# A change to a kernel

A Trainium2 kernel in Tile for eight cores. Each change is traced through the code before it is run; then its result is given, and at the end why.

## The inputs

From the reference program:

~~~python
kernel_name = 'mk_xattn_ffn_d1_seqx_r8_f7040b'
~~~

The reference program's inputs, by name, type and shape, before any split over the cores:

~~~text
x: bfloat16 [16, 128, 256]
ctx_2048: bfloat16 [16, 128, 256]
L0_xattn_Wq: bfloat16 [512, 256]
L0_xattn_Wk: bfloat16 [256, 64]
L0_xattn_Wv: bfloat16 [256, 64]
L0_xattn_Wsk: bfloat16 [256, 64]
L0_xattn_Wsv: bfloat16 [256, 64]
L0_xattn_Wo: bfloat16 [256, 256]
L0_ffn_w1: bfloat16 [1024, 256]
L0_ffn_w2: bfloat16 [256, 1024]
~~~

## The kernel

This version passes the check below.

~~~python
import ml_dtypes
import numpy as np
import concourse.bass as bass
import concourse.tile as tile
from concourse import mybir
ACT = mybir.ActivationFunctionType
ALU = mybir.AluOpType
ENG = mybir.EngineType
BF = mybir.dt.bfloat16
F16 = mybir.dt.float16
F32 = mybir.dt.float32
AX = mybir.AxisListType
EPS = 1e-5
MAGIC = 1536.0
NEG = -1.0e30
ALL = [list(range(8))]
def input_shard_spec():
    eight = ("core_a", "core_b", "hbm")
    return {
        "x": (eight, None, None),
        "ctx_2048": (eight, None, None),
        "L0_ffn_w1": (eight, None),
        "L0_ffn_w2": (None, eight),
    }
def _bias_table():
    kk = np.arange(32)[:, None]
    qq = np.arange(32)[None, :]
    def lane(delta, window):
        ok = (delta >= 0) & (delta < window)
        return delta, ok
    main = [lane(32 + qq - kk, 64), lane(32 + qq - kk, 32), lane(qq - kk, 64), lane(qq - kk, 32)]
    extra = [lane(qq - kk, 64), lane(qq - kk, 32), lane(64 + qq - kk, 64), lane(64 + qq - kk, 64)]
    out = np.zeros((128, 8, 3, 4, 32), np.float32)
    for h in range(32):
        slope = 2.0 ** (-8.0 * h / 32)
        for t, lanes in enumerate((main, main, extra)):
            for l, (delta, ok) in enumerate(lanes):
                r = 32 * ((l + (h // 4) % 2) % 4)
                out[r : r + 32, h // 4, t, h % 4] = np.where(ok, -slope * delta, NEG)
    return out.reshape(128, 3072).astype(ml_dtypes.bfloat16)
def kernel(tc, ins, outs):
    nc = tc.nc
    out = outs[0]
    x, ctxt = ins["x"], ins["ctx_2048"]
    bias_d = nc.inline_tensor(_bias_table(), name="bias_tab")
    ident_d = nc.inline_tensor(np.eye(128, dtype=np.float32).astype(ml_dtypes.bfloat16), name="ident_tab")
    gm = np.zeros((128, 4), np.float32)
    for p in range(128):
        gm[p, (p % 32) // 8] = 1.0 / np.sqrt(8.0)
    gmask_d = nc.inline_tensor(gm, name="gmask_tab")
    with (
        tc.sbuf_pool(name="const", bufs=1) as cp,
        tc.sbuf_pool(name="work", bufs=2) as wp,
        tc.sbuf_pool(name="pexp", bufs=8) as pp,
        tc.psum_pool(name="psum", bufs=1) as ps_pool,
    ):
        def bank(shape, dtype, name, b):
            return ps_pool.tile(shape, dtype, name=name, offset=2048 * b)
        xs = cp.tile([128, 2, 256], BF, name="xs")
        cs = cp.tile([128, 2, 256], BF, name="cs")
        wq = cp.tile([128, 4, 256], BF, name="wq")
        wk = cp.tile([128, 2, 2, 64], BF, name="wk")
        wv = cp.tile([128, 2, 2, 64], BF, name="wv")
        wo = cp.tile([128, 2, 256], BF, name="wo")
        woc = cp.tile([128, 2, 257], BF, name="woc")
        ws = cp.tile([128, 2, 256], BF, name="ws")
        bt = cp.tile([128, 8, 3, 128], BF, name="bt")
        idb = cp.tile([128, 128], BF, name="idb")
        idh = cp.tile([128, 128], F16, name="idh")
        gmask = cp.tile([128, 4], F32, name="gmask")
        mhalf = cp.tile([128, 4], F32, name="mhalf")
        ones = cp.tile([128, 128], F32, name="ones")
        warm = cp.tile([128, 512], BF, name="warm")
        dummy = cp.tile([128, 1], F32, name="dummy")
        wkx = cp.tile([128, 2, 2, 8, 4, 8], BF, name="wkx")
        vtp = [cp.tile([128, 456], BF, name=f"vt{b}") for b in range(2)]
        vt = [t[:, 0:432].rearrange("p (t h d) -> p t h d", t=6, h=8) for t in vtp]
        atc = cp.tile([128, 2, 2, 128], BF, name="atc")
        atx = [cp.tile([128, 2, 128], BF, name=f"atx{b}") for b in range(2)]
        kt = [cp.tile([128, 2, 4, 2, 32], BF, name=f"kt{b}") for b in range(2)]
        kx = [cp.tile([128, 2, 3, 128], BF, name=f"kx{b}") for b in range(2)]
        qb = [cp.tile([128, 2, 4, 128], BF, name=f"qb{b}") for b in range(2)]
        pv = [bank([128, 4, 128], F32, "pv0", 6), None]
        ss = cp.tile([128, 2], F32, name="ss")
        rs = cp.tile([128, 8, 2], F32, name="rs")
        wt_mine = cp.tile([128, 4, 128], BF, name="wt_mine")
        wt = cp.tile([128, 8, 4, 128], BF, name="wt")
        mine = [cp.tile([128, 256], BF, name=f"mine{b}") for b in range(2)]
        ev = [cp.tile([128, 8, 256], BF, name=f"ev{b}") for b in range(2)]
        irms = cp.tile([128, 2], F32, name="irms")
        rms = cp.tile([128, 2], F32, name="rms")
        V, S, G, T = nc.vector, nc.scalar, nc.gpsimd, nc.tensor
        with (
            tc.manual_schedule(engines={ENG.PE, ENG.Activation, ENG.DVE, ENG.Pool, ENG.SP}),
            tc.collective(
                replica_groups=ALL, shared_outs=[rs[:], wt[:], ev[0][:], ev[1][:]], sems=4
            ) as cc,
        ):
            sem_ss, sem_wt, sem_0, sem_1 = cc.sems
            btv = bias_d[:, :].rearrange("p (h t c) -> p h t c", h=8, t=3)
            nc.sync.dma_start(out=xs[:], in_=x.rearrange("b t d -> t b d"))
            S.dma_start(out=cs[:], in_=ctxt.rearrange("b t d -> t b d"))
            nc.sync.dma_start(out=idb[:], in_=ident_d[:, :])
            S.dma_start(out=wk[:, 0], in_=ins["L0_xattn_Wsk"].rearrange("(k p) c -> p k c", p=128))
            nc.sync.dma_start(out=wk[:, 1], in_=ins["L0_xattn_Wk"].rearrange("(k p) c -> p k c", p=128))
            nc.sync.dma_start(out=wq[:], in_=ins["L0_xattn_Wq"].rearrange("(k p) c -> p k c", p=128))
            nc.sync.dma_start(out=gmask[:], in_=gmask_d[:, :])
            nc.sync.dma_start(out=bt[:, 0:2], in_=btv[:, 0:2])
            nc.sync.dma_start(out=ws[:, 0], in_=ins["L0_ffn_w1"][:, :])
            nc.sync.dma_start(
                out=ws[:, 1].rearrange("p (k f) -> p k f", k=2),
                in_=ins["L0_ffn_w2"].rearrange("(k p) f -> p k f", p=128),
            )
            nc.sync.dma_start(out=wv[:, 0], in_=ins["L0_xattn_Wsv"].rearrange("(k p) c -> p k c", p=128))
            nc.sync.dma_start(out=wv[:, 1], in_=ins["L0_xattn_Wv"].rearrange("(k p) c -> p k c", p=128))
            nc.sync.dma_start(out=bt[:, 2:8], in_=btv[:, 2:8])
            nc.sync.dma_start(out=wo[:], in_=ins["L0_xattn_Wo"].rearrange("(k p) c -> p k c", p=128))
            V.memset(warm[:].bitcast(F32), 0.0)
            V.memset(dummy[:], 0.0)
            S.activation(out=dummy[:], in_=dummy[:], func=ACT.Exp)
            G.memset(mhalf[:, 0:2], -0.5)
            G.memset(mhalf[:, 2:4], 0.5)
            G.memset(ones[:], 1.0)
            def init_v(b):
                G.memset(vtp[b][:], 0.0)
                G.memset(vt[b][:, 0:3, :, 8:9], 1.0)
                for ty, lanes in ((3, (0, 1)), (4, (3,)), (5, (2,))):
                    for l in lanes:
                        G.memset(vt[b][32 * l : 32 * l + 32, ty, :, 8:9], 1.0)
            G.memset(kx[0][:], 0.0)
            init_v(0)
            def expand_k(s, eng):
                eng(
                    out=wkx[:, s].rearrange("p k h g d -> p (k h) g d"),
                    in_=wk[:, s].rearrange("p k (h d) -> p (k h) d", d=8).unsqueeze(2).broadcast_to([128, 16, 4, 8]),
                )
            expand_k(0, S.copy)
            def wake(n, bk):
                t = bank([128, 512], F32, f"wake{wake.n}", bk)
                wake.n += 1
                for _ in range(n):
                    T.matmul(t[:], warm[:, 0:128], warm[:], start=True, stop=True, skip_group_check=True)
            wake.n = 0
            wake(6, 2)
            mvs, ves, rstd, xn, xc = [], [], [], [], []
            for b in range(2):
                st = wp.tile([128, V.BN_STATS_DIM], F32, name=f"st{b}")
                mv = cp.tile([128, 3], F32, name=f"mv{b}")
                V.bn_stats(out=st[:], in_=xs[:, b])
                V.bn_aggr(out=mv[:, 0:2], in_=st[:])
                V.tensor_scalar(out=mv[:, 2:3], in0=mv[:, 1:2], scalar1=EPS, scalar2=None, op0=ALU.add)
                r = cp.tile([128, 1], F32, name=f"rstd{b}")
                G.tensor_tensor(out=r[:], in0=mv[:, 2:3], in1=mhalf[:, 0:1], op=ALU.pow)
                mvs.append(mv)
                rstd.append(r)
                xn.append(cp.tile([128, 256], BF, name=f"xn{b}"))
                xc.append(cp.tile([128, 256], F32, name=f"xc{b}"))
                if b == 0:
                    expand_k(1, G.tensor_copy)
            G.memset(kx[1][:], 0.0)
            init_v(1)
            tpc = bank([128, 4, 128], BF, "tpc", 4)
            for b in range(2):
                for c in range(2):
                    T.transpose(tpc[:, 2 * b + c], cs[:, b, c * 128 : c * 128 + 128], idb[:])
            S.copy(out=atc[:].rearrange("p b k t -> p (b k) t"), in_=tpc[:])
            wake(1, 2)
            def norm(b):
                V.tensor_scalar(
                    out=xn[b][:], in0=xs[:, b], scalar1=mvs[b][:, 0:1], scalar2=rstd[b][:, 0:1], op0=ALU.subtract, op1=ALU.mult
                )
                tp = bank([128, 2, 128], BF, f"tpx{b}", (5, 3)[b])
                for c in range(2):
                    T.transpose(tp[:, c], xn[b][:, c * 128 : c * 128 + 128], idb[:])
                V.tensor_copy(out=atx[b][:], in_=tp[:])
            def act(b, s, kc):
                return atc[:, b, kc] if s == 0 else atx[b][:, kc]
            kps, qps = {}, {}
            def proj_kq(b, ch):
                if b == 0 or ch == 0:
                    nch = 1 if b == 0 else 2
                    kt_ = bank([128, nch, 2, 128], F32, f"kp{b}{ch}", ((0, 4)[ch], 7)[b])
                    qt_ = bank([128, nch, 128], F32, f"qp{b}{ch}", ((1, 5)[ch], 4)[b])
                    for k in range(nch):
                        kps[b, ch + k] = kt_[:, k]
                        qps[b, ch + k] = qt_[:, k : k + 1]
                kp, qp = kps[b, ch], qps[b, ch]
                for s in range(2):
                    for kc in range(2):
                        T.matmul(
                            kp[:, s],
                            wkx[:, s, kc, 4 * ch : 4 * ch + 4].rearrange("p h g d -> p (h g d)"),
                            act(b, s, kc),
                            start=(kc == 0),
                            stop=(kc == 1),
                        )
                for kc in range(4):
                    T.matmul(
                        qp[:, 0], wq[:, kc, ch * 128 : ch * 128 + 128], act(b, kc // 2, kc % 2), start=(kc == 0), stop=(kc == 3)
                    )
            def evac_k(b, ch):
                S.copy(
                    out=kt[b][:, ch].rearrange("p c s k -> p s c k"),
                    in_=kps[b, ch].rearrange("p s (c k) -> p s c k", k=32),
                )
            def extra_k(b, chs):
                G.tensor_copy(out=kx[b][:, chs, 0, 0:64], in_=kt[b][:, chs, 0].rearrange("p h s k -> p h (s k)"))
                G.tensor_copy(out=kx[b][:, chs, 1, 96:128], in_=kt[b][:, chs, 0, 0])
                G.tensor_copy(out=kx[b][:, chs, 2, 64:96], in_=kt[b][:, chs, 1, 0])
            def evac_q(b, ch):
                V.tensor_tensor(
                    out=qb[b][:, ch],
                    in0=qps[b, ch].broadcast_to([128, 4, 128]),
                    in1=gmask[:].unsqueeze(2).broadcast_to([128, 4, 128]),
                    op=ALU.mult,
                )
            vps = {}
            def proj_v(b):
                vps[b] = vp = bank([128, 4, 64], F32, f"vp{b}", 5 - b)
                for i in range(4):
                    lanes = ((0, i), (1, i), (0, i + 1), (1, i + 1)) if i < 3 else ((0, 0), (1, 0), (0, 1), (0, 0))
                    for kc in range(2):
                        for l, (s, c) in enumerate(lanes):
                            T.matmul(
                                vp[32 * l : 32 * l + 32, i],
                                act(b, s, kc)[:, 32 * c : 32 * c + 32],
                                wv[:, s, kc],
                                start=(kc == 0),
                                stop=(kc == 1),
                                tile_position=(0, 32 * l),
                                skip_group_check=True,
                            )
            def evac_v(b):
                vp = vps[b]
                V.tensor_copy(out=vt[b][:, 0:3, :, 0:8], in_=vp[:, 0:3].rearrange("p i (h d) -> p i h d", d=8))
                for ty, l, n in ((3, 0, 2), (4, 3, 1), (5, 2, 1)):
                    r = slice(32 * l, 32 * l + 32 * n)
                    V.tensor_copy(out=vt[b][r, ty, :, 0:8], in_=vp[r, 3].rearrange("p (h d) -> p h d", d=8))
            pes = {}
            def scores(u):
                b, ch, jp = u // 4, (u // 2) % 2, u % 2
                ps = bank([128, 2, 512], F32, f"sc{u}", (2, 0)[u % 2])
                for jj in range(2):
                    hk = ch * 4 + jp * 2 + jj
                    for l in range(4):
                        k = 32 * ((l + jj) % 4)
                        src = bt[k : k + 32, hk]
                        T.matmul(
                            ps[32 * l : 32 * l + 32, jj],
                            idb[k : k + 32, k : k + 32],
                            bass.AP(src.tensor, src.offset, [src.ap[0], [128, 2], [128, 2], [1, 128]]),
                            start=True, stop=False, skip_group_check=True, tile_position=(k, 32 * l),
                        )
                for t in range(3):
                    for jj in range(2):
                        j = jp * 2 + jj
                        r = slice(32 * j, 32 * j + 32)
                        i = t + 1
                        T.matmul(
                            ps[:, jj, 128 * t : 128 * t + 128],
                            kt[b][r, ch, t : t + 2].rearrange("p c s k -> p (c s k)"),
                            qb[b][r, ch, :, 32 * i : 32 * i + 32],
                            start=False, stop=False, skip_group_check=True, tile_position=(32 * j, 0),
                        )
                for t, i in enumerate((0, 2, 3)):
                    for jj in range(2):
                        j = jp * 2 + jj
                        r = slice(32 * j, 32 * j + 32)
                        T.matmul(
                            ps[:, jj, 384:512],
                            kx[b][r, ch, t],
                            qb[b][r, ch, :, 32 * i : 32 * i + 32],
                            start=False, stop=(t == 2), skip_group_check=True, tile_position=(32 * j, 0),
                        )
                pe = pp.tile([128, 2, 4, 128], BF, name="pe")
                S.activation(
                    out=pe[:].rearrange("p a b c -> p (a b c)"), in_=ps[:].rearrange("p a b -> p (a b)"), func=ACT.Exp
                )
                pes[u] = pe
            def values(u0):
                b, ch = u0 // 4, (u0 // 2) % 2
                pvt = pv[ch]
                for t in range(6):
                    i = (1, 2, 3, 0, 2, 3)[t]
                    for j in range(4):
                        T.matmul(
                            pvt[32 * j : 32 * j + 32, i],
                            vtp[b][:, 72 * t + 36 * ch + 9 * j : 72 * t + 36 * ch + 9 * j + 32],
                            pes[u0 + j // 2][:, j % 2, min(t, 3)],
                            start=(t == 0), stop=(t == 5), skip_group_check=True, tile_position=(0, 32 * j),
                        )
            ots = {}
            heads = {}
            def heads_a(b, ch):
                tq = wp.tile([128, 16, 32], F32, name="tq")
                V.transpose(out=tq[:].rearrange("p a b -> p (a b)"), in_=pv[ch][:].rearrange("p a b -> p (a b)"))
                heads[b, ch] = [tq]
            def heads_b(b, ch):
                rc = wp.tile([128, 16, 1], F32, name="rc")
                V.reciprocal(out=rc[:], in_=heads[b, ch][0][:, :, 8:9])
                heads[b, ch].append(rc)
            def heads_c(b, ch):
                tq, rc = heads[b, ch]
                on = wp.tile([128, 16, 8], BF, name="on")
                V.tensor_tensor(out=on[:], in0=tq[:, :, 0:8], in1=rc[:].broadcast_to([128, 16, 8]), op=ALU.mult)
                heads[b, ch].append(on)
            def heads_d(b, ch):
                ot = wp.tile([128, 128], BF, name=f"ot{ch}")
                V.transpose(out=ot[:], in_=heads[b, ch][2][:].rearrange("p a b -> p (a b)"))
                ots[b, ch] = ot
            def weights_sumsq():
                sq = wp.tile([128, 256], BF, name="sq")
                for w in range(2):
                    S.activation(out=sq[:], in_=ws[:, w], func=ACT.Square, accum_out=ss[:, w : w + 1])
                inc = cc.remote_dma_broadcast_einops(rs[:], ss[:], remote_sem=sem_ss, repeat="R p f -> S p R f")
                cc.wait_inc(sem_ss, inc, acquire=[rs[:]])
            ms = cp.tile([128, 2], F32, name="ms")
            def weights_scale():
                tot = wp.tile([128, 2], F32, name="tot")
                V.tensor_reduce(out=tot[:], in_=rs[:].rearrange("p r w -> p w r"), axis=AX.X, op=ALU.add)
                tp = bank([128, 2], F32, "wtot", 4)
                T.matmul(tp[:], ones[:], tot[:], start=True, stop=True)
                V.tensor_scalar(out=ms[:], in0=tp[:], scalar1=1.0 / (1024 * 256), scalar2=EPS, op0=ALU.mult, op1=ALU.max)
                G.tensor_tensor(out=rms[:], in0=ms[:], in1=mhalf[:, 0:2], op=ALU.pow)
            wf = cp.tile([128, 4, 128], F16, name="wf")
            def weights_quant():
                for w in range(2):
                    G.tensor_scalar(
                        out=wf[:, 2 * w : 2 * w + 2].rearrange("p a b -> p (a b)"), in0=ws[:, w],
                        scalar1=rms[:, w : w + 1], scalar2=MAGIC, op0=ALU.mult, op1=ALU.add,
                    )
                G.tensor_tensor(out=irms[:], in0=ms[:], in1=mhalf[:, 2:4], op=ALU.pow)
            def weights_turn():
                wtr.append(bank([128, 4, 128], F16, "wtr", 5))
                for c in range(4):
                    T.transpose(wtr[0][:, c], wf[:, c], idh[:])
            wtr = []
            def weights_clip():
                tp = wtr[0]
                wc = wp.tile([128, 4, 128], F16, name="wc")
                V.tensor_scalar(out=wc[:], in0=tp[:], scalar1=MAGIC + 1.0, scalar2=MAGIC - 1.0, op0=ALU.min, op1=ALU.max)
                wtr.append(wc)
            def weights_share():
                wc = wtr[1]
                V.tensor_scalar(out=wt_mine[:], in0=wc[:], scalar1=-MAGIC, scalar2=None, op0=ALU.add)
                inc = cc.remote_dma_broadcast_einops(
                    wt[:].rearrange("p r c f -> p r (c f)"), wt_mine[:].rearrange("p c f -> p (c f)"),
                    remote_sem=sem_wt, repeat="R p f -> S p R f",
                )
                cc.wait_inc(sem_wt, inc, acquire=[wt[:]])
            wsum = cp.tile([128, 2], F32, name="wsum")
            def sum_wo():
                V.tensor_reduce(out=wsum[:], in_=wo[:], axis=AX.X, op=ALU.add)
            def center_wo():
                wneg = wp.tile([128, 2], F32, name="wneg")
                G.tensor_scalar(out=wneg[:], in0=wsum[:], scalar1=-1.0 / 256.0, scalar2=0.0, op0=ALU.mult, op1=ALU.add)
                for c in range(2):
                    G.tensor_scalar(
                        out=woc[:, c, 0:256], in0=wo[:, c], scalar1=wneg[:, c : c + 1], scalar2=1.0, op0=ALU.add, op1=ALU.mult
                    )
                    G.tensor_scalar(
                        out=woc[:, c, 256:257], in0=wneg[:, c : c + 1], scalar1=-1.0, scalar2=0.0, op0=ALU.mult, op1=ALU.add
                    )
            def center_x():
                for b in range(2):
                    nm = wp.tile([128, 1], F32, name="nm")
                    G.tensor_scalar(out=nm[:], in0=mvs[b][:, 0:1], scalar1=-1.0, scalar2=0.0, op0=ALU.mult, op1=ALU.add)
                    G.tensor_scalar(out=xc[b][:], in0=xs[:, b], scalar1=nm[:], scalar2=1.0, op0=ALU.add, op1=ALU.mult)
            st = [dict(), dict()]
            def project(b, bk):
                st[b]["yp"] = yp = bank([128, 257], F32, f"yp{b}", bk)
                for ch in range(2):
                    T.matmul(yp[:], ots[b, ch][:], woc[:, ch], start=(ch == 0), stop=(ch == 1))
            def residual(b):
                c = wp.tile([128, 256], F32, name="cx")
                V.tensor_tensor(out=c[:], in0=st[b]["yp"][:, 0:256], in1=xc[b][:], op=ALU.add)
                st[b]["c"] = c
            def row_max(b):
                sc = wp.tile([128, 4], F32, name="scal")
                V.tensor_reduce(out=sc[:, 0:1], in_=st[b]["c"][:], axis=AX.X, op=ALU.max, apply_absolute_value=True)
                vs = wp.tile([128, 1], F32, name="vs")
                jk = wp.tile([128, 256], BF, name="jkv")
                S.activation(out=jk[:], in_=st[b]["c"][:], func=ACT.Square, accum_out=vs[:])
                st[b].update(sc=sc, vs=vs)
            def row_scale(b):
                sc = st[b]["sc"]
                V.tensor_scalar(
                    out=sc[:, 1:2], in0=sc[:, 0:1], scalar1=float(EPS * np.sqrt(EPS)), scalar2=1.0 / 127.0, op0=ALU.max, op1=ALU.mult
                )
            def row_quant(b):
                sc = st[b]["sc"]
                V.reciprocal(out=sc[:, 2:3], in_=sc[:, 1:2])
                st[b]["uq"] = uq = wp.tile([128, 256], F16, name="uq")
                V.tensor_scalar(out=uq[:], in0=st[b]["c"][:], scalar1=sc[:, 2:3], scalar2=MAGIC, op0=ALU.mult, op1=ALU.add)
            def row_rest(b):
                sc, vs = st[b]["sc"], st[b]["vs"]
                m1 = wp.tile([128, 1], F32, name="m1")
                V.tensor_tensor(out=m1[:], in0=st[b]["yp"][:, 256:257], in1=mvs[b][:, 0:1], op=ALU.add)
                hs = wp.tile([128, 4], F32, name="hs")
                G.tensor_scalar(out=hs[:, 1:2], in0=vs[:], scalar1=1.0 / 256.0, scalar2=EPS, op0=ALU.mult, op1=ALU.add)
                G.tensor_tensor(out=hs[:, 2:3], in0=hs[:, 1:2], in1=mhalf[:, 0:1], op=ALU.pow)
                G.tensor_tensor(out=hs[:, 0:1], in0=sc[:, 1:2], in1=irms[:, 0:1], op=ALU.mult)
                G.tensor_tensor(out=hs[:, 3:4], in0=hs[:, 0:1], in1=hs[:, 2:3], op=ALU.mult)
                x1 = wp.tile([128, 256], F32, name="x1")
                G.tensor_scalar(out=x1[:], in0=st[b]["c"][:], scalar1=m1[:], scalar2=1.0, op0=ALU.add, op1=ALU.mult)
                st[b].update(x1=x1, hs=hs)
            def turn(b, bk):
                st[b]["tp"] = tp = bank([128, 2, 128], F16, f"tpu{b}", bk)
                for k in range(2):
                    T.transpose(tp[:, k], st[b]["uq"][:, k * 128 : k * 128 + 128], idh[:])
            def turn_evac(b, eng):
                st[b]["uqt"] = uqt = wp.tile([128, 2, 128], BF, name="uqt")
                if eng is V:
                    V.tensor_scalar(out=uqt[:], in0=st[b]["tp"][:], scalar1=-MAGIC, scalar2=None, op0=ALU.add)
                else:
                    S.activation(out=uqt[:], in_=st[b]["tp"][:], func=ACT.Copy, bias=-MAGIC)
            def ffn_b(b, bk):
                uqt = st[b]["uqt"]
                st[b]["hp"] = []
                for hf in range(2):
                    hp = bank([128, 512], F32, f"hp{b}{hf}", bk[hf])
                    for c in range(2):
                        T.matmul(hp[:], uqt[:, c], wt[:, 4 * hf : 4 * hf + 4, c], start=(c == 0), stop=(c == 1))
                    st[b]["hp"].append(hp)
            def gelu(b):
                hg = wp.tile([128, 1024], F32, name="hg")
                for hf in range(2):
                    S.activation(
                        out=hg[:, 512 * hf : 512 * hf + 512], in_=st[b]["hp"][hf][:], func=ACT.Gelu, scale=st[b]["hs"][:, 3:4]
                    )
                st[b]["hg"] = hg
            def absmax(b, fused):
                hg = st[b]["hg"]
                hm = wp.tile([128, 3], F32, name="hm")
                s2 = wp.tile([128, 3], F32, name="s2")
                if fused:
                    jk = wp.tile([128, 512], F32, name="jk")
                    V.tensor_tensor_reduce(
                        out=jk[:], in0=hg[:, 0:512], in1=hg[:, 512:1024], scale=1.0, scalar=EPS,
                        op0=ALU.abs_max, op1=ALU.max, accum_out=hm[:, 2:3],
                    )
                else:
                    for hf in range(2):
                        V.tensor_reduce(
                            out=hm[:, hf : hf + 1], in_=hg[:, 512 * hf : 512 * hf + 512], axis=AX.X, op=ALU.max,
                            apply_absolute_value=True,
                        )
                    V.tensor_scalar(out=hm[:, 2:3], in0=hm[:, 0:1], scalar1=hm[:, 1:2], scalar2=EPS, op0=ALU.max, op1=ALU.max)
                V.tensor_scalar(out=s2[:, 0:1], in0=hm[:, 2:3], scalar1=1.0 / 127.0, scalar2=None, op0=ALU.mult)
                V.reciprocal(out=s2[:, 1:2], in_=s2[:, 0:1])
                st[b]["s2"] = s2
            def requant(b, parts):
                hg, s2 = st[b]["hg"], st[b]["s2"]
                st[b]["hq"] = hq = wp.tile([128, 1024], F16, name="hq")
                for eng, lo, hi in parts:
                    if eng is S:
                        S.activation(out=hq[:, lo:hi], in_=hg[:, lo:hi], func=ACT.Copy, scale=s2[:, 1:2], bias=MAGIC)
                    else:
                        eng.tensor_scalar(
                            out=hq[:, lo:hi], in0=hg[:, lo:hi], scalar1=s2[:, 1:2], scalar2=MAGIC, op0=ALU.mult, op1=ALU.add
                        )
                G.tensor_tensor(out=s2[:, 2:3], in0=s2[:, 0:1], in1=irms[:, 1:2], op=ALU.mult)
            def turn_h(b, bk):
                tps = []
                for hf in range(2):
                    tp = bank([128, 4, 128], F16, f"tph{b}{hf}", bk[hf])
                    for f in range(4):
                        T.transpose(tp[:, f], st[b]["hq"][:, (4 * hf + f) * 128 : (4 * hf + f) * 128 + 128], idh[:])
                    tps.append(tp)
                st[b]["tps"] = tps
            def hq_evac(b, engs):
                st[b]["hqt"] = hqt = wp.tile([128, 8, 128], BF, name="hqt")
                for hf in range(2):
                    if engs[hf] is V:
                        V.tensor_scalar(
                            out=hqt[:, 4 * hf : 4 * hf + 4], in0=st[b]["tps"][hf][:], scalar1=-MAGIC, scalar2=None, op0=ALU.add
                        )
                    else:
                        S.activation(out=hqt[:, 4 * hf : 4 * hf + 4], in_=st[b]["tps"][hf][:], func=ACT.Copy, bias=-MAGIC)
            def ffn_c(b, bk):
                st[b]["fp"] = fp = bank([128, 256], F32, f"fp{b}", bk)
                for f in range(8):
                    T.matmul(fp[:], st[b]["hqt"][:, f], wt[:, f, 2:4], start=(f == 0), stop=(f == 7))
            def result(b):
                V.scalar_tensor_tensor(
                    out=mine[b][:], in0=st[b]["fp"][:], scalar=st[b]["s2"][:, 2:3], in1=st[b]["x1"][:], op0=ALU.mult, op1=ALU.add
                )
            ov = out.rearrange("(r b) t d -> b t r d", r=8)
            def send(b):
                sem = (sem_0, sem_1)[b]
                inc = cc.remote_dma_broadcast_einops(ev[b][:], mine[b][:], remote_sem=sem, repeat="R p f -> S p R f")
                cc.wait_inc(sem, inc, acquire=[ev[b][:]])
                nc.sync.dma_start(out=ov[b], in_=ev[b][:])
            norm(0)
            proj_kq(0, 0)
            norm(1)
            evac_k(0, 0)
            extra_k(0, slice(0, 1))
            evac_q(0, 0)
            proj_kq(0, 1)
            evac_k(0, 1)
            extra_k(0, slice(1, 2))
            evac_q(0, 1)
            weights_sumsq()
            G.tensor_copy(out=idh[:], in_=idb[:])
            scores(0)
            scores(1)
            weights_scale()
            proj_v(0)
            evac_v(0)
            weights_quant()
            scores(2)
            proj_kq(1, 0)
            proj_kq(1, 1)
            evac_k(1, 0)
            evac_k(1, 1)
            extra_k(1, slice(0, 2))
            evac_q(1, 0)
            evac_q(1, 1)
            pv[1] = bank([128, 4, 128], F32, "pv1", 7)
            scores(3)
            values(0)
            weights_turn()
            heads_a(0, 0)
            weights_clip()
            heads_b(0, 0)
            weights_share()
            heads_c(0, 0)
            sum_wo()
            heads_d(0, 0)
            center_wo()
            center_x()
            scores(4)
            scores(5)
            values(2)
            proj_v(1)
            heads_a(0, 1)
            heads_b(0, 1)
            heads_c(0, 1)
            heads_d(0, 1)
            evac_v(1)
            scores(6)
            scores(7)
            values(4)
            project(0, 4)
            residual(0)
            row_max(0)
            heads_a(1, 0)
            row_scale(0)
            heads_b(1, 0)
            row_quant(0)
            heads_c(1, 0)
            values(6)
            heads_d(1, 0)
            turn(0, 5)
            row_rest(0)
            heads_a(1, 1)
            turn_evac(0, S)
            heads_b(1, 1)
            ffn_b(0, (4, 5))
            heads_c(1, 1)
            heads_d(1, 1)
            gelu(0)
            project(1, 0)
            residual(1)
            row_max(1)
            row_scale(1)
            row_quant(1)
            row_rest(1)
            turn(1, 1)
            turn_evac(1, S)
            absmax(0, False)
            requant(0, ((G, 0, 512), (G, 512, 1024)))
            ffn_b(1, (2, 3))
            gelu(1)
            turn_h(0, (4, 5))
            hq_evac(0, (S, S))
            ffn_c(0, 6)
            absmax(1, False)
            result(0)
            send(0)
            requant(1, ((V, 0, 512), (S, 512, 1024)))
            turn_h(1, (0, 1))
            hq_evac(1, (V, S))
            ffn_c(1, 7)
            result(1)
            send(1)
~~~

## The check

Each version is built for the chip and then run in the instruction-level simulator with its race detector on. The run must end, and the outputs must be finite and agree with the reference within bounds. A version can fail by a data race, a semaphore race, a deadlock, NaN or inf, wrong values, a read of memory that it has not written, or a refusal by the build. The simulator fills memory that was never written with NaN and refuses most reads of bytes that still belong to an earlier tile. Tile gives a tile its slot at its first write; tiles of one tag take their slots in the order in which the code first writes them, while other ready work may be reordered; a deadlock over slots is found when the kernel is built.

## Change 1, to the kernel above

~~~diff
--- before.py
+++ after.py
@@ -73,14 +73,13 @@
         warm = cp.tile([128, 512], BF, name="warm")
         dummy = cp.tile([128, 1], F32, name="dummy")
         wkx = cp.tile([128, 2, 2, 8, 4, 8], BF, name="wkx")
-        vtp = [cp.tile([128, 456], BF, name=f"vt{b}") for b in range(2)]
-        vt = [t[:, 0:432].rearrange("p (t h d) -> p t h d", t=6, h=8) for t in vtp]
+        vt = [cp.tile([128, 6, 8, 32], BF, name=f"vt{b}") for b in range(2)]
         atc = cp.tile([128, 2, 2, 128], BF, name="atc")
         atx = [cp.tile([128, 2, 128], BF, name=f"atx{b}") for b in range(2)]
         kt = [cp.tile([128, 2, 4, 2, 32], BF, name=f"kt{b}") for b in range(2)]
         kx = [cp.tile([128, 2, 3, 128], BF, name=f"kx{b}") for b in range(2)]
         qb = [cp.tile([128, 2, 4, 128], BF, name=f"qb{b}") for b in range(2)]
-        pv = [bank([128, 4, 128], F32, "pv0", 6), None]
+        pv = [bank([128, 4, 2, 32], F32, "pv0", 6), None]
         ss = cp.tile([128, 2], F32, name="ss")
         rs = cp.tile([128, 8, 2], F32, name="rs")
         wt_mine = cp.tile([128, 4, 128], BF, name="wt_mine")
@@ -117,16 +116,19 @@
             nc.sync.dma_start(out=wo[:], in_=ins["L0_xattn_Wo"].rearrange("(k p) c -> p k c", p=128))
             V.memset(warm[:].bitcast(F32), 0.0)
             V.memset(dummy[:], 0.0)
+            for b in range(2):
+                V.memset(vt[b][:].rearrange("p t h d -> p (t h d)").bitcast(F32), 0.0)
             S.activation(out=dummy[:], in_=dummy[:], func=ACT.Exp)
             G.memset(mhalf[:, 0:2], -0.5)
             G.memset(mhalf[:, 2:4], 0.5)
             G.memset(ones[:], 1.0)
+            blocks = (1, 2, 3, 0, 2, 3)
+            cols = [16 * (i % 2) for i in blocks]
             def init_v(b):
-                G.memset(vtp[b][:], 0.0)
-                G.memset(vt[b][:, 0:3, :, 8:9], 1.0)
-                for ty, lanes in ((3, (0, 1)), (4, (3,)), (5, (2,))):
-                    for l in lanes:
-                        G.memset(vt[b][32 * l : 32 * l + 32, ty, :, 8:9], 1.0)
+                for ty, lo, n in ((0, 0, 4), (1, 0, 4), (2, 0, 4), (3, 0, 2), (4, 3, 1), (5, 2, 1)):
+                    for l in range(lo, lo + n) if n < 4 else (None,):
+                        r = slice(0, 128) if l is None else slice(32 * l, 32 * l + 32)
+                        G.memset(vt[b][r, ty, :, cols[ty] + 8 : cols[ty] + 9], 1.0)
             G.memset(kx[0][:], 0.0)
             init_v(0)
             def expand_k(s, eng):
@@ -232,10 +234,15 @@
                             )
             def evac_v(b):
                 vp = vps[b]
-                V.tensor_copy(out=vt[b][:, 0:3, :, 0:8], in_=vp[:, 0:3].rearrange("p i (h d) -> p i h d", d=8))
+                V.tensor_copy(
+                    out=vt[b][:, 0:3:2, :, 16:24], in_=vp[:, 0:3:2].rearrange("p i (h d) -> p i h d", d=8)
+                )
+                V.tensor_copy(out=vt[b][:, 1, :, 0:8], in_=vp[:, 1].rearrange("p (h d) -> p h d", d=8))
                 for ty, l, n in ((3, 0, 2), (4, 3, 1), (5, 2, 1)):
                     r = slice(32 * l, 32 * l + 32 * n)
-                    V.tensor_copy(out=vt[b][r, ty, :, 0:8], in_=vp[r, 3].rearrange("p (h d) -> p h d", d=8))
+                    V.tensor_copy(
+                        out=vt[b][r, ty, :, cols[ty] : cols[ty] + 8], in_=vp[r, 3].rearrange("p (h d) -> p h d", d=8)
+                    )
             pes = {}
             def scores(u):
                 b, ch, jp = u // 4, (u // 2) % 2, u % 2
@@ -281,32 +288,36 @@
                 b, ch = u0 // 4, (u0 // 2) % 2
                 pvt = pv[ch]
                 for t in range(6):
-                    i = (1, 2, 3, 0, 2, 3)[t]
                     for j in range(4):
                         T.matmul(
-                            pvt[32 * j : 32 * j + 32, i],
-                            vtp[b][:, 72 * t + 36 * ch + 9 * j : 72 * t + 36 * ch + 9 * j + 32],
-                            pes[u0 + j // 2][:, j % 2, min(t, 3)],
-                            start=(t == 0), stop=(t == 5), skip_group_check=True, tile_position=(0, 32 * j),
+                            pvt[32 * j : 32 * j + 32, :, blocks[t] // 2],
+                            vt[b][:, t, ch * 4 + j],
+                            pes[u0 + j // 2][:, j % 2, min(t, 3)].rearrange("p (g q) -> p g q", q=32),
+                            start=(t in (0, 1)), stop=(t in (3, 5)), skip_group_check=True, tile_position=(0, 32 * j),
                         )
             ots = {}
             heads = {}
             def heads_a(b, ch):
-                tq = wp.tile([128, 16, 32], F32, name="tq")
-                V.transpose(out=tq[:].rearrange("p a b -> p (a b)"), in_=pv[ch][:].rearrange("p a b -> p (a b)"))
+                tq = wp.tile([128, 4, 4, 16], F32, name="tq")
+                V.transpose(
+                    out=tq[:].rearrange("p g i d -> p (g i d)"), in_=pv[ch][:].rearrange("p g t q -> p (g t q)")
+                )
                 heads[b, ch] = [tq]
             def heads_b(b, ch):
-                rc = wp.tile([128, 16, 1], F32, name="rc")
-                V.reciprocal(out=rc[:], in_=heads[b, ch][0][:, :, 8:9])
+                rc = wp.tile([128, 4, 4, 1], F32, name="rc")
+                V.reciprocal(out=rc[:, :, :, 0], in_=heads[b, ch][0][:, :, :, 8].rearrange("p g i -> p i g"))
                 heads[b, ch].append(rc)
             def heads_c(b, ch):
                 tq, rc = heads[b, ch]
-                on = wp.tile([128, 16, 8], BF, name="on")
-                V.tensor_tensor(out=on[:], in0=tq[:, :, 0:8], in1=rc[:].broadcast_to([128, 16, 8]), op=ALU.mult)
+                on = wp.tile([128, 4, 4, 8], BF, name="on")
+                V.tensor_tensor(
+                    out=on[:], in0=tq[:, :, :, 0:8].rearrange("p g i d -> p i g d"),
+                    in1=rc[:].broadcast_to([128, 4, 4, 8]), op=ALU.mult,
+                )
                 heads[b, ch].append(on)
             def heads_d(b, ch):
                 ot = wp.tile([128, 128], BF, name=f"ot{ch}")
-                V.transpose(out=ot[:], in_=heads[b, ch][2][:].rearrange("p a b -> p (a b)"))
+                V.transpose(out=ot[:], in_=heads[b, ch][2][:].rearrange("p i g d -> p (i g d)"))
                 ots[b, ch] = ot
             def weights_sumsq():
                 sq = wp.tile([128, 256], BF, name="sq")
@@ -429,26 +440,19 @@
                         out=hg[:, 512 * hf : 512 * hf + 512], in_=st[b]["hp"][hf][:], func=ACT.Gelu, scale=st[b]["hs"][:, 3:4]
                     )
                 st[b]["hg"] = hg
-            def absmax(b, fused):
-                hg = st[b]["hg"]
-                hm = wp.tile([128, 3], F32, name="hm")
-                s2 = wp.tile([128, 3], F32, name="s2")
-                if fused:
-                    jk = wp.tile([128, 512], F32, name="jk")
-                    V.tensor_tensor_reduce(
-                        out=jk[:], in0=hg[:, 0:512], in1=hg[:, 512:1024], scale=1.0, scalar=EPS,
-                        op0=ALU.abs_max, op1=ALU.max, accum_out=hm[:, 2:3],
-                    )
-                else:
-                    for hf in range(2):
-                        V.tensor_reduce(
-                            out=hm[:, hf : hf + 1], in_=hg[:, 512 * hf : 512 * hf + 512], axis=AX.X, op=ALU.max,
-                            apply_absolute_value=True,
-                        )
-                    V.tensor_scalar(out=hm[:, 2:3], in0=hm[:, 0:1], scalar1=hm[:, 1:2], scalar2=EPS, op0=ALU.max, op1=ALU.max)
+            def absmax_a(b, hf):
+                if hf == 0:
+                    st[b]["hm"] = wp.tile([128, 3], F32, name="hm")
+                V.tensor_reduce(
+                    out=st[b]["hm"][:, hf : hf + 1], in_=st[b]["hg"][:, 512 * hf : 512 * hf + 512], axis=AX.X, op=ALU.max,
+                    apply_absolute_value=True,
+                )
+            def absmax_b(b):
+                hm = st[b]["hm"]
+                st[b]["s2"] = s2 = wp.tile([128, 3], F32, name="s2")
+                V.tensor_scalar(out=hm[:, 2:3], in0=hm[:, 0:1], scalar1=hm[:, 1:2], scalar2=EPS, op0=ALU.max, op1=ALU.max)
                 V.tensor_scalar(out=s2[:, 0:1], in0=hm[:, 2:3], scalar1=1.0 / 127.0, scalar2=None, op0=ALU.mult)
                 V.reciprocal(out=s2[:, 1:2], in_=s2[:, 0:1])
-                st[b]["s2"] = s2
             def requant(b, parts):
                 hg, s2 = st[b]["hg"], st[b]["s2"]
                 st[b]["hq"] = hq = wp.tile([128, 1024], F16, name="hq")
@@ -517,7 +521,7 @@
             extra_k(1, slice(0, 2))
             evac_q(1, 0)
             evac_q(1, 1)
-            pv[1] = bank([128, 4, 128], F32, "pv1", 7)
+            pv[1] = bank([128, 4, 2, 32], F32, "pv1", 7)
             scores(3)
             values(0)
             weights_turn()
@@ -531,55 +535,62 @@
             center_wo()
             center_x()
             scores(4)
+            values(2)
             scores(5)
-            values(2)
-            proj_v(1)
             heads_a(0, 1)
             heads_b(0, 1)
             heads_c(0, 1)
             heads_d(0, 1)
+            proj_v(1)
+            scores(6)
             evac_v(1)
-            scores(6)
-            scores(7)
-            values(4)
             project(0, 4)
             residual(0)
+            scores(7)
+            S.activation(out=dummy[:], in_=dummy[:], func=ACT.Gelu)
             row_max(0)
+            row_scale(0)
+            row_quant(0)
+            turn(0, 5)
+            values(4)
             heads_a(1, 0)
-            row_scale(0)
+            row_rest(0)
+            turn_evac(0, V)
+            ffn_b(0, (4, 5))
             heads_b(1, 0)
-            row_quant(0)
             heads_c(1, 0)
+            heads_d(1, 0)
             values(6)
-            heads_d(1, 0)
-            turn(0, 5)
-            row_rest(0)
             heads_a(1, 1)
-            turn_evac(0, S)
             heads_b(1, 1)
-            ffn_b(0, (4, 5))
             heads_c(1, 1)
             heads_d(1, 1)
+            wake(4, 1)
             gelu(0)
             project(1, 0)
+            absmax_a(0, 0)
             residual(1)
             row_max(1)
+            absmax_a(0, 1)
             row_scale(1)
             row_quant(1)
+            absmax_b(0)
             row_rest(1)
             turn(1, 1)
             turn_evac(1, S)
-            absmax(0, False)
-            requant(0, ((G, 0, 512), (G, 512, 1024)))
+            requant(0, ((G, 0, 512), (V, 512, 1024)))
             ffn_b(1, (2, 3))
+            turn_h(0, (4, 5))
+            hq_evac(0, (S, V))
             gelu(1)
-            turn_h(0, (4, 5))
-            hq_evac(0, (S, S))
             ffn_c(0, 6)
-            absmax(1, False)
+            absmax_a(1, 0)
             result(0)
+            absmax_a(1, 1)
+            absmax_b(1)
             send(0)
             requant(1, ((V, 0, 512), (S, 512, 1024)))
+            wake(2, 7)
             turn_h(1, (0, 1))
             hq_evac(1, (V, S))
             ffn_c(1, 7)
~~~

### Trace

1. Hunks in order.
   - `vtp`/`vt` become one tile per batch, [128, 6, 8, 32] BF (3072 B per partition instead of 912).
   - `pv0` becomes [128, 4, 2, 32] F32 at bank 6 (1024 B).
   - A DVE memset of both `vt` tiles is added. `blocks`, `cols` and a new `init_v` write the ones columns.
   - `evac_v` writes column 0 or 16 by block parity.
   - `values` uses a paired output, 32-wide weights and new start/stop flags.
   - `heads_a..d` index [4, 4, 16] instead of [16, 32].
   - `absmax` splits into `absmax_a`/`absmax_b`. The fused branch goes.
   - `pv1` at bank 7 gets the new shape.
   - The main sequence is reordered. A Gelu on `dummy`, `wake(4, 1)` and `wake(2, 7)` are added, and some engines change.

2. `vt` contents. `blocks = (1, 2, 3, 0, 2, 3)` gives `cols` = (16, 0, 16, 0, 0, 16). The memset covers 6·8·32 = 1536 bf16, which is 768 fp32 words, so every byte is written. Ones go to columns 24, 8, 24, 8, 8, 24.
   `evac_v` writes `0:3:2` (types 0 and 2) at 16:24, type 1 at 0:8, and types 3, 4, 5 at `cols[ty]`. All agree with `cols`. The rows of types 3, 4 and 5 that are not named stay zero, as the lanes require. No unwritten read here. Growth is 2·2160 = 4320 B, and it is small.

3. Operand legality in `values`. The output `pvt[32 * j : 32 * j + 32, :, blocks[t] // 2]` is [32, 4, 32] with a step of 64 fp32 over g. The moving operand is 128 columns seen as (g q) = 4×32. The stationary operand is [128, 32]. Column tile 32·j matches the output partitions. It stays in one bank. Legal.

4. Layout of the result. For pair p = i//2 the 32 output rows hold the even block in rows 0..15 and the odd block in rows 16..31. `heads_a` transposes each 32×32 block, so column 32·(2g+p)+16·parity+d becomes `tq[:, g, 2p+parity, d]`. That is i = 2p+parity, so the [4, 4, 16] view is right. Denominators sit at d = 8, as `heads_b` reads, and `on` is ordered (i, g, d), as the old [16, 8] was. The layout is sound provided the sums are.

5. Accumulation flags. `start=(t in (0, 1)), stop=(t in (3, 5))`. The trips for j = 0, quadrant 0, bank 6:
   - t=0: block 1, pair 0, start. Rows 16..24 of pair 0 receive block 1; the other rows receive 0.
   - t=1: block 2, pair 1, start.
   - t=2: block 3, pair 1, adds.
   - t=3: block 0, pair 0, no start.
   - t=4: block 2, pair 1, adds.
   - t=5: block 3, pair 1, adds.

   Question: does pair 0 keep its t=0 sum until t=3? The Trainium skill's PSUM page says that a start matmul clears the written bits of the whole 2 KiB bank on the quadrants it writes, not just of the columns it addresses. It also says that a later matmul without start overwrites where the bit is clear. Pairs 0 and 1 share bank 6 and, for each j, quadrant j. The start at t=1 therefore clears the bits of pair 0, and t=3 overwrites pair 0 rather than adding.

6. Check of that rule against the old code. The old version started only at t=0, on block 1, and its t=1 to block 2 had no start. `values(4)` reuses `pv[0]`, whose blocks already held the result of `values(0)` with bits set. That passes only if the start on block 1 also cleared the bits of blocks 0, 2 and 3. The checked version thus relies on the same bank-wide clear. `skip_group_check=True` turns off the group check at this call, so no refusal is to be expected from it.

7. Consequence. At t=3 the weights are `vt[b][:, 3, head]`, with nonzero columns only in 0..8 since `cols[3]` = 0. Columns 16..31 are zero from the memset. The overwrite puts exact zeros in rows 16..31 of pair 0, because `pes` is finite (exponentials, masked lanes going to 0). Block 1 has no other contributor: only t=0 names it.
   So `tq[:, g, 1, 0:9]` is 0 for every g, on every batch and head. `heads_b` takes the reciprocal of `tq[:, :, :, 8]`, and for i=1 this is 1/0, inf. `heads_c` multiplies 0 by inf, which is NaN in `on`. `ot0` and `project` carry it on to the output. It does not depend on the schedule.
   Pair 1 is sound: t=1 clears and writes, then t=2, 4 and 5 find their bits set and add.

8. `values(2)` before `scores(5)`. It needs `pes` 2 and 3, both made by then, and `pv[1]` at bank 7, allocated before `scores(3)`. `pe` has 8 slots for 8 units. Closed.

9. Banks 4 and 5. `proj_v(1)` writes bank 4, `evac_v(1)` reads it, and only afterwards does `project(0, 4)` write it. `row_rest(0)` reads `yp` before `ffn_b(0, (4, 5))` takes bank 4, and `turn_evac(0, V)` reads `tpu0` before bank 5 goes. Code order leaves a reader ahead of each new writer, and Tile supplies the waits. Closed.

10. The wakes. Bank 1 belonged to `sc7`, whose Exp precedes `wake(4, 1)` in code, and `turn(1, 1)` follows. Bank 7's `pv1` is last read by `heads_a(1, 1)`, before `wake(2, 7)`; then comes `ffn_c(1, 7)`. The wake inputs come from the memset of `warm`, so they are finite. Closed.

11. Order of `absmax`. `absmax_a(b, 0)` makes `hm` after `gelu(b)`, and both halves precede `absmax_b(b)`. `s2` is made there, before `requant` and `result`. For batch 1, `hm` and `s2` take second slots of two. Closed.

12. `values(4)` after `turn(0, 5)`. It reads `vt[1]` after `evac_v(1)` and overwrites `pv0`, last read by `heads_a(0, 0)`. `tq`, `rc` and `on` are third users of 2-slot tags whose first users have been read by `heads_d(0, 0)`. `ot0` and `ot1` each have two slots for two batches. No slot cycle. Closed.

13. Semaphores. `send` and the `wait_inc` calls keep their own semaphores and their relative order. Nothing is altered.

14. Weighing. No build refusal, race or slot cycle is found. The one fault, the second start in a shared bank and quadrant (step 5), is certain. It is first met at `heads_b(0, 0)`, where a zero denominator gives inf and then NaN. The outcome could be read as wrong values only if the reciprocal of zero were finite, and nothing in the code clamps it. The forecast is inf or NaN on the way to the output.

Verdict before the run: it produces NaN or inf (chance of passing: 4 in 100).

### Result

The version produced NaN or inf.

~~~text
concourse.bass_interp.WorkerFailure: Worker process crashed during simulation: 1 (exit code 1), 2 (exit code 1), 3 (exit code 1), 4 (exit code 1), 5 (exit code 1), 6 (exit code 1), 7 (exit code 1), 8 (exit code 1)
Worker 1 raised bass_rust.NonfiniteError: rc_470 has 4096 nonfinite elements, 25%
(The other workers' errors are in this exception's `raised`, and on stderr.)
~~~

## Trying a fix

Step 5 found this fault. Nonfinite `rc_470` is the reciprocal taken in `heads_b`, and its 25% matches the i=1 quarter whose denominators step 7 finds zero. The repair must start each bank and quadrant once per `values` call, at t=0.

~~~diff
--- before.py
+++ after.py
@@ -294,5 +294,5 @@
                             vt[b][:, t, ch * 4 + j],
                             pes[u0 + j // 2][:, j % 2, min(t, 3)].rearrange("p (g q) -> p g q", q=32),
-                            start=(t in (0, 1)), stop=(t in (3, 5)), skip_group_check=True, tile_position=(0, 32 * j),
+                            start=(t == 0), stop=(t == 5), skip_group_check=True, tile_position=(0, 32 * j),
                         )
             ots = {}
~~~

The start at t=0 clears the bits of both pairs in quadrant j. The write at t=1 overwrites pair 1 on clear bits, and t=2, 4 and 5 add to it. The write at t=3 now adds to pair 0, so block 1 keeps its sums. No space or semaphore count changes. The remaining risk is a fault in the reordered tail, which the first run may not have reached; its bank and slot order looks sound. Chance of passing: 92 in 100.

The patched version passed the check.

The passing run confirms that one start per bank and quadrant in each `values` call cures the fault; the patched version was not run on a chip. Nothing of the change is given up. The try's words "must start each bank and quadrant once" are too strong: a start at t=1 as well would be harmless if t=0 and t=3 were both issued before it. The change to `stop=(t == 5)` was not tested alone, and the flag has no observable effect on trn2.

## Why change 1 failed

The deciding rule is on the Trainium skill's PSUM page: a start clears the written bits of the whole 2 KiB bank on the quadrants written, though not the data, and a later matmul without start overwrites where a bit is clear. Before the change `start=(t == 0)` protected these lines, with one start per bank and quadrant in each `values` call.

On a chip the harm is real: the skill page gives this loss as measured on trn2, without any error raised; this kernel was not run there.

The trace in hindsight. The forecast of NaN or inf was right. Step 5 decided it, and step 7 carried it to the reciprocal in `heads_b`. The words in step 6 that `skip_group_check=True` "turns off the group check" rest on the parameter's name; the simulation did get past these matmuls as far as `rc`. The first run stopped at `rc`, so, slot deadlocks apart, which are found when the kernel is built, it could not settle the closings of steps 8 to 13. The patched version keeps the changed main sequence, layouts and wakes, and its pass bears those closings out within the check.

To carry over. When a start flag is added or moved in a PSUM bank and quadrant, list the matmuls there in issue order and check that neither that matmul nor a later one must add to a value written before that start.
